# A change to a kernel

A Trainium2 kernel in raw Bass. Each change is traced through the code before it is run; then its result is given, and at the end why.

## The inputs

From the reference program:

~~~python
kernel_name = 'mk_decoder_postln_d4_seqx_r8_c3b6ec'
~~~

The reference program's inputs, by name, type and shape:

~~~text
x: float32 [8, 128, 256]
ctx_1024: float32 [8, 128, 128]
fside_BxSx2_0: float32 [8, 128, 2]
mask_BxS2_bf1: bool [8, 128]
L0_attn_Win: float32 [12320, 256]
L0_attn_Wout: float32 [256, 2048]
L0_attn_A_log: float32 [32]
L0_attn_dt_bias: float32 [32]
L0_attn_conv_w_x: float32 [32, 64, 4]
L0_attn_conv_w_b: float32 [32, 128, 4]
L0_attn_conv_w_c: float32 [32, 128, 4]
L0_xattn_Wq: float32 [256, 256]
L0_xattn_Wkv: float32 [128, 512]
L0_xattn_Wout: float32 [256, 256]
L0_xattn_bout: float32 [256]
L0_ffn_Wr: float32 [256, 8]
L0_ffn_br: float32 [8]
L0_ffn_Wd: float32 [8, 256, 16]
L0_ffn_bd: float32 [8, 16]
L0_ffn_Wu: float32 [8, 16, 256]
L0_ffn_bu: float32 [8, 256]
L1_attn_W_x: float32 [96, 256]
L1_attn_W_dt: float32 [256, 64]
L1_attn_b_dt: float32 [256]
L1_attn_A_log: float32 [256, 16]
L1_attn_D: float32 [256]
L1_xattn_Wq: float32 [256, 256]
L1_xattn_bq: float32 [256]
L1_xattn_Wk: float32 [128, 256]
L1_xattn_bk: float32 [256]
L1_xattn_Wv: float32 [128, 256]
L1_xattn_bv: float32 [256]
L1_xattn_Wkv_dca: float32 [128, 512]
L1_xattn_bkv_dca: float32 [512]
L1_xattn_qn_w: float32 [16]
L1_xattn_qn_b: float32 [16]
L1_xattn_kn_w: float32 [16]
L1_xattn_kn_b: float32 [16]
L1_xattn_kn_dca_w: float32 [16]
L1_xattn_kn_dca_b: float32 [16]
L1_xattn_Wo: float32 [256, 256]
L1_xattn_bo: float32 [256]
L1_ffn_w1: float32 [704, 256]
L1_ffn_w2: float32 [256, 704]
L1_ffn_w3: float32 [704, 256]
L2_attn_Wq: float32 [256, 256]
L2_attn_bq: float32 [256]
L2_attn_Wk: float32 [256, 256]
L2_attn_bk: float32 [256]
L2_attn_Wv: float32 [256, 256]
L2_attn_bv: float32 [256]
L2_attn_Wo: float32 [256, 256]
L2_attn_bo: float32 [256]
L2_xattn_Wq: float32 [256, 2048]
L2_xattn_Wk: float32 [128, 1024]
L2_xattn_Wv: float32 [128, 1024]
L2_xattn_Wo: float32 [2048, 256]
L2_ffn_weight: float32 [256, 256]
L2_ffn_scale: float32 [256]
L2_ffn_expert_masks: float32 [32, 256, 256]
L2_ffn_router_w: float32 [32, 256]
L3_attn_Wq: float32 [256, 256]
L3_attn_Wk: float32 [256, 256]
L3_attn_Wv: float32 [256, 256]
L3_attn_Wo: float32 [256, 256]
L3_xattn_Wq: float32 [256, 256]
L3_xattn_Wkv: float32 [128, 512]
L3_xattn_Wout: float32 [256, 256]
L3_xattn_bout: float32 [256]
L3_ffn_w_gate: float32 [704, 256]
L3_ffn_w_up: float32 [704, 256]
L3_ffn_w_down: float32 [256, 704]
L3_ffn_up_reorder_index: int32 [256]
L3_ffn_down_reorder_index: int32 [704]
~~~

## The kernel

This version passes the check below. Parts that the changes do not touch are left out, as marked.

~~~python
from collections import namedtuple
from contextlib import ExitStack
import numpy as np
import concourse.bass as bass
from concourse import mybir
F32 = mybir.dt.float32
F32R = mybir.dt.float32r
BF16 = mybir.dt.bfloat16
F16 = mybir.dt.float16
I32 = mybir.dt.int32
U16 = mybir.dt.uint16
ALU = mybir.AluOpType
ACT = mybir.ActivationFunctionType
AX = mybir.AxisListType
P = 128
B = 8
D = 256
DC = D // P
T = B * P
SSM_H = 32
# ... lines 21 to 28 left out
        self.sem = ctx.enter_context(nc.semaphore(name))
        self.base = 0
        self.here = 0
    def up(self, trips=1):
        self.here += trips
        return self.sem
    def at(self, n):
        return n + (self.base + CREDIT + 1)
# ... lines 37 to 39 left out
class Chain:
    def __init__(self, nc, ctx, name):
        self.sem = ctx.enter_context(nc.semaphore(name))
        self.n = 0
        self.loop = None
    def then(self, eng, ins):
        self.n += 1
        ins.then_inc(self.sem, 1)
        eng.wait_ge(self.sem, self.n if self.loop is None else self.loop + self.n)
    def enter(self, i, per_trip):
        self.before, self.per_trip = self.n, per_trip
        self.loop = i * per_trip
    def leave(self, trips):
        assert self.n - self.before == self.per_trip, (self.n - self.before, self.per_trip)
        self.n = self.before + trips * self.per_trip
        self.loop = None
def rows(a):
    k = a.shape[0] // P
    return a.reshape(k, P, -1).transpose(1, 0, 2).reshape(P, -1)
def tall(a):
    out = np.zeros((-(-a.shape[0] // P) * P, a.shape[1]), a.dtype)
    out[:a.shape[0]] = a
    return out
def padded(a):
# ... lines 64 to 69 stand in the diff
def column(v):
    return np.asarray(v).reshape(-1, P).T
def swap_pairs(w):
    n = w.shape[1]
    return w.reshape(w.shape[0], n // 2, 2)[:, :, ::-1].reshape(w.shape[0], n)
def pack_rope_attention(i, pre):
    wq, wkv = i[pre + "Wq"], i[pre + "Wkv"]
    wk, wv = wkv[:, :D], wkv[:, D:]
    return [("wq", rows(wq)), ("wq_swapped", rows(swap_pairs(wq))), ("wk", wk), ("wk_swapped", swap_pairs(wk)),
            ("wv", wv), ("wo", rows(i[pre + "Wout"])), ("bo", everywhere(i[pre + "bout"]))]
def pack_self_attention(i, pre, bias):
    out = [("wq", rows(i[pre + "Wq"].T)), ("wk", rows(i[pre + "Wk"].T)), ("wv", rows(i[pre + "Wv"].T)),
           ("wo", rows(i[pre + "Wo"].T))]
    if bias:
        out += [("bq", column(i[pre + "bq"])), ("bk", column(i[pre + "bk"])), ("bv", everywhere(i[pre + "bv"])),
                ("bo", everywhere(i[pre + "bo"]))]
# ... lines 86 to 88 left out
def pack(i, name):
    pre = name + "_"
    if name in ("L0_xattn", "L3_xattn"):
        return pack_rope_attention(i, pre)
    if name in ("L2_attn", "L3_attn"):
        return pack_self_attention(i, pre, name == "L2_attn")
    if name == "L0_attn":
        return [("wo", rows(i[pre + "Wout"].T)), ("w_dt", rows(i[pre + "Win"][-SSM_H:].T)), ("a_log", everywhere(i[pre + "A_log"])),
                ("dt_bias", everywhere(i[pre + "dt_bias"])),
                ("conv", np.stack([ssm_tiles(i[pre + "conv_w_x"], i[pre + "conv_w_b"], i[pre + "conv_w_c"])[h] for h in range(SSM_H // 2)], 1)
                 .reshape(P, -1))]
    if name == "L1_xattn":
        H, hd = 16, 16
        heads = lambda a: a.reshape(-1, H, 2 * hd)
        keys = lambda a: heads(a)[:, :, :hd].reshape(-1, D)
        values = lambda a: heads(a)[:, :, hd:].reshape(-1, D)
        w = np.concatenate([i[pre + "Wk"], i[pre + "Wv"]], axis=1)
        b = np.concatenate([i[pre + "bk"], i[pre + "bv"]])[None]
        w_dca, b_dca = i[pre + "Wkv_dca"], i[pre + "bkv_dca"][None]
        n = P - DCA
        none = np.zeros((1, D), b.dtype)
        by_token = lambda first, rest: np.concatenate([np.repeat(first, n, axis=0), np.repeat(rest, DCA, axis=0)])
        norm = [(k, np.tile(i[pre + k], P // hd)[:, None]) for k in ("qn_w", "qn_b", "kn_w", "kn_b", "kn_dca_w", "kn_dca_b")]
        return [("wq", rows(i[pre + "Wq"])), ("bq", everywhere(i[pre + "bq"])), ("wk", keys(w)), ("wv", values(w)),
                ("wk_dca", w_dca[:, :D]), ("wv_dca", w_dca[:, D:]), ("bk", by_token(keys(b), b_dca[:, :D])),
                ("bv", np.concatenate([by_token(values(b), none), by_token(none, b_dca[:, D:])], axis=1)),
                ("wo", rows(i[pre + "Wo"])), ("bo", everywhere(i[pre + "bo"])), *norm]
    if name == "L2_xattn":
        by_head = lambda a: a.reshape(a.shape[0], -1, P).transpose(2, 1, 0).reshape(P, -1)
        return [("wq", by_head(i[pre + "Wq"])), ("wk", by_head(i[pre + "Wk"])), ("wv", by_head(i[pre + "Wv"])), ("wo", rows(i[pre + "Wo"]))]
    if name == "L0_ffn":
# ... lines 120 to 126 stand in the diff
        return [("wx_dt", rows(wx[:, :RANK])), ("wx_bc", rows(np.concatenate([bc, bc, bc], axis=1))), ("w_dt", i[pre + "W_dt"].T),
                ("b_dt", column(i[pre + "b_dt"])), ("a_log", rows(i[pre + "A_log"])), ("d", column(i[pre + "D"]))]
    if name == "L1_ffn":
        return [("up", np.concatenate([rows(i[pre + "w1"].T), rows(i[pre + "w3"].T)], axis=1)),
                ("down", rows(tall(i[pre + "w2"].T)))]
    if name == "L2_ffn":
        return [("router", rows(i[pre + "router_w"].T)), ("weight", rows(i[pre + "weight"].T)), ("scale", everywhere(i[pre + "scale"]))]
    if name == "L3_ffn":
        return [("gate", rows(tall(i[pre + "w_gate"]))), ("up", rows(tall(i[pre + "w_up"]))), ("down", rows(i[pre + "w_down"])),
                ("count", everywhere(np.arange(HID, dtype=np.float32)))]
    return []
def ssm_tiles(x, b, c):
    n = SSM_H // 2
    x = x.reshape(n, 1, P, -1)
    b, c = b.reshape(n, 2, P, -1), c.reshape(n, 2, P, -1)
    return np.concatenate([x, b, c], axis=1).transpose(0, 2, 1, 3)
def ssm_weights(w):
    n = SSM_H // 2
    wx, wz, wb, wc, _ = np.split(w, np.cumsum([SSM_H * 64, SSM_H * 64, SSM_H * P, SSM_H * P]))
    tiles = ssm_tiles(wx, wb, wc).transpose(0, 3, 2, 1).reshape(n, D, 5 * P)
    z = wz.reshape(n, P, D).transpose(0, 2, 1)
    tiles = np.concatenate([tiles, np.zeros_like(z)], axis=2).reshape(n, DC, P, 2, 3 * P).transpose(0, 3, 2, 1, 4)
    return tiles, wz.T.reshape(DC, P, 4, 4 * P).transpose(2, 1, 0, 3)
# ... lines 150 to 181 left out
    at, out = 0, {}
# ... lines 183 to 204 left out
class Program:
    def __init__(self, nc, dram, layouts, out, ctx):
        self.nc, self.dram, self.layouts, self.out = nc, dram, layouts, out
        sb = lambda name, shape, dt=F32: ctx.enter_context(nc.sbuf_tensor(name, shape, dt))
        self.psum = ctx.enter_context(nc.psum_tensor("psum", [P, 8 * 512], F32))
        self.bank = [self.psum[:, n * 512:(n + 1) * 512] for n in range(8)]
# ... lines 211 to 225 left out
    def c(self, name):
        at, n = self.layouts["const"][0][name]
        return self.const[:, at:at + n]
    def c16(self, name):
        at, n = CONST16[name]
        return self.const16[:, at:at + n]
    def w(self, name):
        at, n = self.layouts[SUBLAYERS[self.sub]][0][name]
        return self.arena[self.sub % 2][:, at:at + n]
    def wc(self, name, chunks):
        return self.w(name).rearrange("p (k n) -> p k n", k=chunks)
# ... lines 237 to 248 left out
    def _(sync):
        for sig in p.signals.values():
            sync.sem_inc(sig.sem, CREDIT)
def load_inputs(p, x, const):
    nc, s = p.nc, p.s
    with nc.Block(no_gpsimd_drain=True) as block:
        @block.sync
        def _(sync):
            for dst, src in ((p.X[:, :, :], x), (p.const[:, :], const)):
                sync.dma_start(dst, src).then_inc(s.loaded.up(16), 16)
            n = p.layouts[SUBLAYERS[p.sub]][1]
            if n:
                sync.dma_start(p.arena[p.sub % 2][:, :n], p.dram[SUBLAYERS[p.sub]]).then_inc(s.loaded.up(16), 16)
            sync.wait_ge(s.loaded.sem, s.loaded.at(s.loaded.here - 1))
# ... lines 263 to 267 left out
            nc.vector.tensor_copy(p.c16("ident"), p.c("ident"))
# ... lines 269 to 279 left out
        def _(pe):
            for b in range(B):
                for c in range(DC):
                    ins = nc.tensor.transpose(p.bank[b // 2][:, (b % 2 * DC + c) * P:(b % 2 * DC + c + 1) * P],
                                              p.X[:, b, c * P:(c + 1) * P], p.c("ident"))
                if b % 2:
                    ins.then_inc(s.xT_psum.up(), 1)
        @block.scalar
        def _(act):
            for j in range(B // 2):
                act.wait_ge(s.xT_psum.sem, s.xT_psum.at(j))
                xT_out(nc.scalar.copy, p, j, p.bank[j])
    p.close()
def xT_out(copy, p, j, bank):
    dst = p.XT[:, :, 2 * j * P:(2 * j + 2) * P].rearrange("p c (b t) -> p b c t", b=2)
    return copy(dst, bank[:, :].rearrange("p (b c t) -> p b c t", b=2, c=DC))
def epilogue(p, O=None, y=None, bias=None, last=False):
    nc, s, bank = p.nc, p.s, p.bank
    with ExitStack() as ctx, nc.Block(no_gpsimd_drain=True) as block:
        sb = lambda name, shape, dt=F32: ctx.enter_context(nc.sbuf_tensor(f"{name}_{p.sub}", shape, dt))
        OT = sb("OT", [P, B, DC, P]) if O is not None else None
# ... lines 301 to 304 left out
        added = sb("added", [P, B, D]) if y is not None or O is not None else None
        J = B // 2
        @block.sync
        def _(sync):
            if p.weights_total is not None:
                sync.wait_ge(s.weights_loaded.sem, p.weights_total)
            if last:
                for j in range(J):
                    sync.wait_ge(s.x_ready.sem, s.x_ready.at(j))
                    sync.dma_start(p.out[:, 2 * j:2 * j + 2, :], p.X[:, 2 * j:2 * j + 2, :]).then_inc(s.stored.up(16), 16)
                sync.wait_ge(s.stored.sem, s.stored.at(s.stored.here - 1))
        @block.tensor
        def _(pe):
            for j in range(J + 1):
                if O is not None and j < J:
                    for b in (2 * j, 2 * j + 1):
                        for c in range(DC):
                            k = b % 2 * DC + c
                            ins = nc.tensor.transpose(bank[4 + j][:, k * P:(k + 1) * P], O[:, b, c * P:(c + 1) * P],
                                                      p.c("ident"))
                    ins.then_inc(s.oT_psum.up(), 1)
# ... lines 326 to 339 stand in the diff
                    pe.wait_ge(s.x_ready.sem, s.x_ready.at(j))
                    for b in (2 * j, 2 * j + 1):
                        for c in range(DC):
                            k = b % 2 * DC + c
                            ins = nc.tensor.transpose(bank[4 + j][:, k * P:(k + 1) * P], p.X[:, b, c * P:(c + 1) * P],
                                                      p.c("ident"))
                    ins.then_inc(s.xT_psum.up(), 1)
        @block.scalar
        def _(act):
            if O is not None:
                for j in range(J):
                    act.wait_ge(s.oT_psum.sem, s.oT_psum.at(j))
                    nc.scalar.copy(OT[:, 2 * j:2 * j + 2, :, :].rearrange("p b c t -> p (b c t)"), bank[4 + j][:, :]
                                   ).then_inc(s.oT_ready.up(), 1)
            for j in range(J + 2):
# ... lines 355 to 358 left out
                if j >= 2 and not last:
                    act.wait_ge(s.xT_psum.sem, s.xT_psum.at(j - 2))
                    xT_out(nc.scalar.copy, p, j - 2, bank[4 + j - 2])
# ... lines 362 to 388 left out
        def _(pool):
            if bias is not None:
                both = bias.rearrange("p (o n) -> p o n", o=1).broadcast_to([P, 2, D])
                for j in range(J):
                    nc.gpsimd.tensor_tensor(p.X[:, 2 * j:2 * j + 2, :], p.X[:, 2 * j:2 * j + 2, :], both, ALU.add
                                            ).then_inc(s.bias_added.up(), 1)
# ... lines 395 to 400 left out
        for kind, _, eng in kinds:
# ... lines 402 to 413 left out
def project(p, QT, KT, V, rope, cross, scale, biased, heads):
    nc, s, bank = p.nc, p.s, p.bank
# ... lines 416 to 423 left out
    tiles = Tiles(p, kinds)
    with ExitStack() as ctx, nc.Block(no_gpsimd_drain=True) as block:
# ... lines 426 to 431 left out
        def _(pool):
            nc.gpsimd.memset(by_head[:, :, :, 0, hd], 1.0)
            nc.gpsimd.memset(V[:, :, heads * (hd + 1):], 0.0)
        @block.sync
        def _(sync):
            p.load_next(sync)
# ... lines 438 to 455 left out
        def _(act):
            for n, name, k in tiles.of("act"):
                act.wait_ge(s.tile_ready.sem, s.tile_ready.at(n))
                if name == "wv":
                    ins = nc.scalar.copy(values(k), of_head(bank[n % 8][:, :]))
                else:
                    dst = (QT if name == "wq" else KT)[:, k[0], k[1] * 512:(k[1] + 1) * 512]
                    ins = nc.scalar.mul(dst, bank[n % 8][:, :], scale if name == "wq" else 1.0)
                ins.then_inc(s.tile_out_act.up(), 1)
        @block.vector
        def _(dve):
            for n, name, k in tiles.of("dve"):
# ... lines 468 to 476 left out
                dst = (QT if name[:2] == "wq" else KT)[:, k[0], half]
# ... lines 478 to 490 left out
def attend(p, QT, KT, V, O, heads, causal=False, parts=((0, P),), beside=None):
    nc, s, bank = p.nc, p.s, p.bank
# ... lines 493 to 502 left out
    with ExitStack() as ctx, nc.Block(no_gpsimd_drain=True) as block:
        sb = lambda name, shape, dt=F32: ctx.enter_context(nc.sbuf_tensor(f"{name}_{p.sub}", shape, dt))
# ... lines 505 to 515 left out
        half = sb("half", [P, 2, D]) if np_ == 2 else None
# ... lines 517 to 521 left out
        group = lambda r: slice(32 * r, 32 * r + 32)
        @block.sync
        def _(sync):
            sync.dma_start(pick_bits[:, :], p.dram["pick"][:, (np_ - 1) * 4 * P:np_ * 4 * P]).then_inc(s.loaded.up(16), 16)
        @block.gpsimd
        def _(pool):
            nc.gpsimd.memset(pieces[:, :, :], 0.0).then_inc(s.values_spread.up(), 1)
            for b in range(B):
# ... lines 530 to 533 left out
                for c in range(DC):
                    ins = nc.gpsimd.tensor_tensor(K1[:, b % 2, c, :, :], KT[:, c:c + 1, t].broadcast_to([P, per_row, P]),
                                                  within.rearrange("p (h o) -> p h o", o=1).broadcast_to([P, per_row, P]), ALU.mult)
                    ins.then_inc(s.operands_ready.up(), 1)
# ... lines 538 to 542 left out
        def _(pe):
            def score(u, r):
                b, c0 = u // per_b, (u % per_b) * span
                if r == 0:
                    pe.wait_ge(s.operands_ready.sem, s.operands_ready.at(b * DC + c0 + span - 1))
# ... lines 548 to 560 left out
                    ins = nc.tensor.matmul(score_bank(r)[:, :], p.c16("ident"), p.c16("after_row"), start=False, stop=True)
                ins.then_inc(s.scores_ready.up(), 1)
            def turn_limits(u):
                pe.wait_ge(s.limits_ready.sem, s.limits_ready.at(u))
                nc.tensor.transpose(turned, pieces[:, u % 2, :], p.c16("ident")).then_inc(s.limitsT_psum.up(), 1)
# ... lines 566 to 577 left out
                        nc.tensor.matmul(exponents[r][:, :], p.c16("ident"), p.c16("before_row"), start=False, stop=False)
# ... lines 579 to 607 left out
                        ins = nc.tensor.transpose(turned_bank(k)[:, slot * P:(slot + 1) * P], heads_read[:, u % 2, k, slot, :], p.c("ident"))
# ... lines 609 to 635 left out
        def _(act):
            nc.scalar.preload_act_table(ACT.Exp)
            def copy_read(u):
                for k in range(np_):
# ... lines 640 to 642 left out
                    nc.scalar.copy(heads_read[:, u % 2, k, :, :].rearrange("p h q -> p (h q)"), raw_bank(k)[:, :]).then_inc(s.read_copied.up(), 1)
            for u in range(U + 2):
                if u < U:
                    act.wait_ge(s.limitsT_psum.sem, s.limitsT_psum.at(u))
                    nc.scalar.copy(piecesT[:, u % 2, :], turned).then_inc(s.limitsT_ready.up(), 1)
                if u >= 2 and np_ == 1:
                    copy_read(u - 2)
                if u < U:
# ... lines 651 to 653 left out
                    for k in range(2):
                        nc.scalar.activation(PT[:, u % 2, 2 * k:2 * k + 2, :, :].rearrange("p r h q -> p (r h q)"),
                                             p.psum[:, (2 + 2 * k) * 512:(4 + 2 * k) * 512], ACT.Exp).then_inc(s.probs_ready.up(), 1)
# ... lines 657 to 705 left out
    nc, s, bank = p.nc, p.s, p.bank
    with ExitStack() as ctx, nc.Block(no_gpsimd_drain=True) as block:
        sb = lambda name, shape, dt=F32: ctx.enter_context(nc.sbuf_tensor(name, shape, dt))
# ... lines 709 to 712 left out
        def _(sync):
            sync.dma_start(position[:, :], pos).then_inc(s.loaded.up(16), 16)
            sync.dma_start(p.ctxT[:, :], ctxT).then_inc(s.weights_loaded.up(16), 16)
            sync.wait_ge(s.weights_loaded.sem, s.weights_loaded.at(15))
        @block.tensor
        def _(pe):
            pe.wait_ge(s.loaded.sem, s.loaded.at(15))
            for half in range(2):
                ins = nc.tensor.matmul(bank[half][:, :], p.c("angle")[0:2, :], position[:, half * 512:(half + 1) * 512],
                                       start=True, stop=True)
            ins.then_inc(s.tile_ready.up(), 1)
# ... lines 724 to 737 left out
        def _(act):
            act.wait_ge(s.x_ready.sem, s.x_ready.at(0))
            nc.scalar.activation(p.sin[:, :], angle[:, :], ACT.Sin)
            nc.scalar.activation(p.cos[:, :], turns[:, :], ACT.Sin, bias=p.tiny[:, 2:3], scale=-1.0)
    p.close()
def attention_sublayer(p, heads, rope=False, cross=False, biased=False, causal=False):
    nc = p.nc
    with ExitStack() as ctx:
        sb = lambda name, shape, dt=F32: ctx.enter_context(nc.sbuf_tensor(f"{name}_{p.sub}", shape, dt))
        QT, KT, V = sb("QT", [P, DC, T]), sb("KT", [P, DC, T]), sb("V", [P, B, D + heads + 32])
        O = sb("O", [P, B, D])
# ... lines 749 to 751 left out
def two_part_attention(p):
    nc, s, bank = p.nc, p.s, p.bank
    H, hd = 16, 16
    n_main = P - DCA
    with ExitStack() as ctx:
        sb = lambda name, shape, dt=F32: ctx.enter_context(nc.sbuf_tensor(f"{name}_{p.sub}", shape, dt))
        QT, KT, V = sb("QT", [P, DC, T]), sb("KT", [P, DC, T]), sb("V", [P, B, 2 * (D + H) + 32])
        O = sb("O", [P, B, D])
        ternary = p.ternary
        with ExitStack() as inner:
# ... lines 762 to 771 left out
            with nc.Block(no_gpsimd_drain=True) as block:
                @block.sync
                def _(sync):
                    p.load_next(sync)
                @block.gpsimd
                def _(pool):
# ... lines 778 to 784 left out
                    nc.gpsimd.tensor_copy(token(ctx_dca)[:, :, n_main:], token(p.ctxT)[:, :, n_main:]
                                          ).then_inc(s.operands_ready.up(), 1)
                @block.tensor
                def _(pe):
                    wq = p.wc("wq", DC)
                    for n, (kind, k) in enumerate(tiles):
                        if n >= 8:
                            pe.wait_ge(s.tile_out_dve.sem, s.tile_out_dve.at(n - 8))
                        if kind == "k" and k == 0:
                            pe.wait_ge(s.operands_ready.sem, s.operands_ready.at(0))
                        for b in ((k,) if kind == "v" else (2 * k, 2 * k + 1)):
                            t = slice(b * P, (b + 1) * P)
                            dst = bank[n % 8][:, b % 2 * D:(b % 2 + 1) * D]
# ... lines 798 to 824 left out
            with nc.Block(no_gpsimd_drain=True) as block:
                @block.vector
                def _(dve):
# ... lines 828 to 849 left out
                    for j in range(B // 2):
                        dve.wait_ge(s.xT_psum.sem, s.xT_psum.at(B // 2 + j))
                        dst, src = transposed(1, j)
# ... lines 853 to 857 left out
                def _(act):
# ... lines 859 to 868 left out
                    for j in range(B // 2):
                        act.wait_ge(s.xT_psum.sem, s.xT_psum.at(j))
                        dst, src = transposed(0, j)
# ... lines 872 to 883 left out
                                ins = nc.tensor.transpose(bank[n][:, at * P:(at + 1) * P], raw[k][:, b, c * P:(c + 1) * P], p.c("ident"))
# ... lines 885 to 888 left out
def grouped_attention(p):
    nc, s, bank = p.nc, p.s, p.bank
    H, KV = 16, 8
    G = H // 4
    N = B * G
    with ExitStack() as ctx:
        sb = lambda name, shape, dt=F32: ctx.enter_context(nc.sbuf_tensor(name, shape, dt))
# ... lines 896 to 905 left out
        sums = sb("sums_g", [P, 2, 4])
# ... lines 907 to 909 left out
        OT = sb("OT_g", [P, 2, 4, P])
# ... lines 911 to 916 left out
        wo = p.wc("wo", H)
# ... lines 918 to 922 left out
        with nc.Block(no_gpsimd_drain=True) as block:
            @block.sync
            def _(sync):
                sync.dma_start(mask_u8[:, :], p.dram["mask_columns"]).then_inc(s.loaded.up(16), 16)
                sync.dma_start(row_u8[:, :], p.dram["mask_row"]).then_inc(s.loaded.up(16), 16)
                sync.dma_start(values[:, :, :], p.dram["ctx_rows"]).then_inc(s.loaded.up(16), 16)
            @block.gpsimd
            def _(pool):
                pool.wait_ge(s.loaded.sem, s.loaded.at(47))
                p.pool_chain.then(pool, nc.gpsimd.tensor_copy(mask[:, :], mask_u8[:, :]))
                nc.gpsimd.tensor_scalar(neg_row[:, :], row_u8[:, :], 1.0, -NEG, ALU.subtract, ALU.mult).then_inc(s.masked_ready.up(), 1)
                nc.gpsimd.tensor_tensor(values[:, :, :], values[:, :, :], mask[:, :].rearrange("p (b o) -> p b o", o=1).broadcast_to([P, B, P]), ALU.mult
                                        ).then_inc(s.operands_ready.up(), 1)
            @block.tensor
            def _(pe):
# ... lines 938 to 944 left out
                pe.wait_ge(s.operands_ready.sem, s.operands_ready.at(0))
# ... lines 946 to 954 left out
            def _(act):
                nc.scalar.copy(XT_hi[:, :, :], p.XT[:, :, :]).then_inc(s.x_ready.up(), 1)
                for j in range(H // 2):
                    act.wait_ge(s.tile_ready.sem, s.tile_ready.at(j))
                    nc.scalar.activation(M[:, 0, 2 * j:2 * j + 2, :, :].rearrange("p h c n -> p (h c n)"), bank[j][:, :], ACT.Copy, scale=scale
                                         ).then_inc(s.tile_out_act.up(), 1)
                for j in range(0, H // 2, 2):
                    act.wait_ge(s.tile_ready.sem, s.tile_ready.at(H // 2 + j))
                    nc.scalar.copy(onward[:, 2 * j:2 * j + 2, :].rearrange("p h n -> p (h n)"), bank[j][:, :])
# ... lines 964 to 976 left out
        with nc.Block(no_gpsimd_drain=True) as block:
            @block.sync
            def _(sync):
                p.load_next(sync)
                for n, (at, cols, _, _, _) in enumerate(fp8.jobs):
                    if n >= 2:
                        sync.wait_ge(s.wq_ready.sem, s.wq_ready.at(n - 2))
                    sync.dma_start(stage[:, n % 2, :cols], p.dram["L3_ffn"][:, at:at + cols]).then_inc(staged[n % 2].up(16), 16)
# ... lines 985 to 1014 left out
                        ins = nc.tensor.transpose(psumT[n % 2][:, h * P:(h + 1) * P], probs[:, n % 2, h, :], p.c("ident"))
# ... lines 1016 to 1044 left out
            def _(act):
                nc.scalar.preload_act_table(ACT.Exp)
                for n in range(N + 3):
# ... lines 1048 to 1055 left out
                    if n >= 3:
# ... lines 1057 to 1059 left out
                        nc.scalar.copy(OT[:, (n - 3) % 2, :, :].rearrange("p h t -> p (h t)"), psumO[(n - 3) % 2][:, :]).then_inc(s.oT_ready.up(), 1)
# ... lines 1061 to 1111 left out
        sb = lambda name, shape, dt=F32: ctx.enter_context(p.nc.sbuf_tensor(name, shape, dt))
        where = p.layouts["L3_ffn"][0]
        self.jobs, self.at, total = [], [], 0
# ... lines 1115 to 1128 left out
    then = lambda ins: p.dve_chain.then(dve, ins)
# ... lines 1130 to 1135 left out
def quantise_x(p, dve, fp8, xq, xtop, xby, xback, v, big, inv):
    nc = p.nc
    then = lambda ins: p.dve_chain.then(dve, ins)
# ... lines 1139 to 1146 left out
    for lo in (0, 4):
# ... lines 1148 to 1151 left out
        dst = xq[:, rows_, :].rearrange("p b n -> p (b n)")
# ... lines 1153 to 1159 left out
        sb = lambda name, shape, dt=F32: ctx.enter_context(p.nc.sbuf_tensor(name, shape, dt))
# ... lines 1161 to 1163 left out
        self.sums, self.scale, self.inv = sb("abs_sums", [P, 3]), sb("weight_scale", [P, 3]), sb("weight_inv", [P, 3])
        sub = SUBLAYERS.index("L1_ffn")
        of = lambda name: p.arena[sub % 2][:, p.layouts["L1_ffn"][0][name][0]:sum(p.layouts["L1_ffn"][0][name])]
# ... lines 1167 to 1173 left out
        then = lambda ins: self.p.dve_chain.then(dve, ins)
# ... lines 1175 to 1180 left out
def fp8_weights(p, up16, down16, spread, then_x):
    nc, s, bank = p.nc, p.s, p.bank
    jobs, top = p.fp8.jobs, p.fp8.top
    with ExitStack() as ctx, nc.Block(no_gpsimd_drain=True) as block:
        sb = lambda name, shape, dt=F32: ctx.enter_context(nc.sbuf_tensor(name, shape, dt))
# ... lines 1186 to 1192 left out
        def _(sync):
            sync.dma_start(index[:, :], p.dram["down_index"]).then_inc(s.loaded.up(16), 16)
        @block.vector
        def _(dve):
            then = lambda ins: p.dve_chain.then(dve, ins)
            for n, (_, _, K, _, _) in enumerate(jobs):
                nc.vector.tensor_scalar(diag[:K, n, :], p.c("ident")[:K, :], top[:K, n:n + 1], None, ALU.mult).then_inc(s.wq_ready.up(), 1)
            dve.wait_ge(s.loaded.sem, s.loaded.at(15))
            then(nc.vector.tensor_copy(indexf[:, :], index[:, :]))
            for c in range(HC):
                ins = nc.vector.tensor_scalar(perm[:KH[c], c, :], p.w("count")[:KH[c], :], indexf[:KH[c], c:c + 1], None, ALU.is_equal)
            ins.then_inc(s.operands_ready.up(), 1)
            then_x(dve)
        @block.tensor
        def _(pe):
# ... lines 1208 to 1213 left out
                    ins = nc.tensor.transpose(wide(n % 2)[:m, k * P:k * P + K], p.fp8.of(n)[:, k * P:k * P + m], p.c16("ident")[:K, :K])
                ins.then_inc(s.wT_psum.up(), 1)
            pe.wait_ge(s.wT_ready.sem, s.wT_ready.at(len(jobs) - 1))
            pe.wait_ge(s.operands_ready.sem, s.operands_ready.at(0))
# ... lines 1218 to 1240 left out
    nc, s, bank = p.nc, p.s, p.bank
    with ExitStack() as ctx:
        sb = lambda name, shape, dt=F32: ctx.enter_context(nc.sbuf_tensor(f"{name}_{p.sub}", shape, dt))
# ... lines 1244 to 1253 left out
        up = sb("up", [P, 2, HID])
# ... lines 1255 to 1270 left out
                def _(sync):
                    p.load_next(sync)
                @block.vector
                def _(dve):
                    then_x(dve)
# ... lines 1276 to 1304 left out
                            ins = nc.tensor.transpose(wide(6 + r)[:KH[c], c * P:(c + 1) * P], hq[:, r, c * P:c * P + KH[c]], p.c16("ident"))
# ... lines 1306 to 1389 left out
def state_space(p):
    nc, s, bank = p.nc, p.s, p.bank
    PAIRS, TILES, TAPS = SSM_H // 2, 5, 4
    weights_here = (s.weights0, s.weights1)
    with ExitStack() as ctx:
        sb = lambda name, shape, dt=F32: ctx.enter_context(nc.sbuf_tensor("ssm_" + name, shape, dt))
        gated = sb("gated", [P, PAIRS, T])
        at = p.layouts[SUBLAYERS[p.sub + 1]][1]
# ... lines 1398 to 1405 left out
        with ExitStack() as inner:
# ... lines 1407 to 1431 left out
            with ExitStack() as first, nc.Block(no_gpsimd_drain=True) as block:
# ... lines 1433 to 1437 left out
                def _(sync):
                    for g in range(4):
                        landed = s.loaded if g == 0 else s.weights0
                        sync.dma_start(z_raw[g].rearrange("p (c n) -> p c n", c=DC), p.dram["ssm_z"][g]).then_inc(landed.up(16), 16)
                    p.load_next(sync)
# ... lines 1443 to 1487 left out
                def _(act):
                    nc.scalar.copy(XT_hi[:, :, :], p.XT[:, :, :]).then_inc(s.x_ready.up(), 1)
                    nc.scalar.activation(a[:, :], p.w("a_log"), ACT.Exp).then_inc(s.exp_ready.up(), 1)
                    act.wait_ge(s.loaded.sem, s.loaded.at(15))
                    nc.scalar.copy(z_split[0][0][:, :], z_raw[0]).then_inc(s.hq_ready.up(), 1)
# ... lines 1493 to 1500 left out
                def _(dve):
# ... lines 1502 to 1520 left out
                    R = SSM_H
# ... lines 1522 to 1542 left out
            with nc.Block(no_gpsimd_drain=True) as block:
# ... lines 1544 to 1593 left out
                def _(pe):
# ... lines 1595 to 1598 left out
                    def step(m, r, has_a, has_b, has_next, trips):
# ... lines 1600 to 1608 left out
                        def decay_sums(pair_m, g):
                            half, head = g // 2, g % 2
                            R = 3 * SSM_H
                            to = decay_bank(g)
                            pick = lambda sign: third[:R, sign, bass.ds(pair_m * 2 + head, 1)].broadcast_to([R, P])
                            nc.tensor.matmul(to[:, :], p.c16("ident"), p.c16("before_row"), start=True, stop=False)
# ... lines 1615 to 1638 left out
                                ins = nc.tensor.transpose(bank[6 + half][:, b % 4 * P:(b % 4 + 1) * P], xs[:, b * P:(b + 1) * P], p.c("ident"))
# ... lines 1640 to 1676 left out
                def _(act):
                    def step(m, r, has_a, has_b, has_next, trips):
# ... lines 1679 to 1683 left out
                        def silu(m, r, tile):
# ... lines 1685 to 1687 left out
                            dst = xs[:, :] if tile == 0 else bc[r][tile - 1][:, :]
                            nc.scalar.activation(dst, conv[:, (r + tile) % 2, :], ACT.Silu).then_inc(s.conv_silu.up(trips), 1)
# ... lines 1690 to 1713 left out
                        if has_b:
                            act.wait_ge(s.y_part.sem, s.y_part.at(m * 4 + -1))
                            act.wait_ge(s.gated_ready.sem, s.gated_ready.at(m + -2))
                            nc.scalar.copy(y_copy[:, :], p.psum[:, 4 * 512:6 * 512]).then_inc(s.y_copied.up(trips), 1)
                            act.wait_ge(s.squares_summed.sem, s.squares_summed.at(m + -2))
                            nc.scalar.activation(square[:, :], p.psum[:, 4 * 512:6 * 512], ACT.Square).then_inc(s.square_ready.up(trips), 1)
# ... lines 1720 to 1784 left out
        zeros = sb("zeros", [P, 512], BF16)
        wo = p.wc("wo", PAIRS)
        turned = lambda n: p.psum[:, (4 + 2 * (n % 2)) * 512:(6 + 2 * (n % 2)) * 512]
        with nc.Block(no_gpsimd_drain=True) as block:
            @block.gpsimd
            def _(pool):
                two = p.c("ones").rearrange("p (o n) -> p o n", o=1).broadcast_to([P, 2, P])
                halves = lambda a: a.rearrange("p (o n) -> p o n", o=2)
                for n in range(PAIRS):
                    if n >= 2:
                        pool.wait_ge(s.pv_done.sem, s.pv_done.at(n - 2))
                    p.pool_chain.then(pool, nc.gpsimd.tensor_tensor(halves(wo_part[0][:, n % 2, :]), halves(wo[:, n, :]), two, ALU.mult))
                    nc.gpsimd.tensor_tensor(wo_part[1][:, n % 2, :], wo[:, n, :], wo_part[0][:, n % 2, :].bitcast(F32), ALU.subtract
                                            ).then_inc(s.split_ready.up(), 1)
            @block.vector
            def _(dve):
                then = lambda ins: p.dve_chain.then(dve, ins)
                nc.vector.memset(zeros[:, :], 0.0).then_inc(s.added.up(), 1)
# ... lines 1803 to 1806 left out
                def scale(n):
                    if n >= 2:
                        dve.wait_ge(s.oT_psum.sem, s.oT_psum.at(n - 2))
                    nc.vector.tensor_tensor(
                        scaled[:, n % 2, :].rearrange("p (k n) -> p k n", n=64), gated[:, n, :].rearrange("p (k n) -> p k n", n=64),
                        squares[:, n, :].rearrange("p (k o) -> p k o", o=1).broadcast_to([P, 2 * B, 64]), ALU.mult).then_inc(s.scaled_ready.up(), 1)
# ... lines 1813 to 1829 left out
                        nc.tensor.matmul(bank[b // 2][:, at:at + P], p.XT[:, c, b * P:(b + 1) * P], p.c("ident"), start=(at == 0), stop=False)
# ... lines 1831 to 1835 left out
                        ins = nc.tensor.transpose(turned(n)[:, b * P:(b + 1) * P], scaled[:, n % 2, b * P:(b + 1) * P], p.c("ident"))
# ... lines 1837 to 1850 left out
                    ins = nc.tensor.matmul(bank[j][:, :], p.c16("ident"), zeros[:, :], start=False, stop=True)
                ins.then_inc(s.y_ready.up(), 1)
            @block.scalar
            def _(act):
                act.wait_ge(s.moments_ready.sem, s.moments_ready.at(0))
                nc.scalar.activation(squares[:, :, :], squares[:, :, :], ACT.Sqrt).then_inc(s.deviation_ready.up(), 1)
                for n in range(PAIRS):
                    act.wait_ge(s.oT_psum.sem, s.oT_psum.at(n))
                    if n >= 2:
                        act.wait_ge(s.pv_done.sem, s.pv_done.at(n - 2))
                    nc.scalar.copy(scaledT[0][:, n % 2, :, :].rearrange("p b t -> p (b t)"), turned(n)).then_inc(s.oT_ready.up(), 1)
                act.wait_ge(s.y_ready.sem, s.y_ready.at(0))
                nc.scalar.copy(p.X[:, :, :].rearrange("p b n -> p (b n)"), p.psum[:, 0:4 * 512])
        p.close()
        epilogue(p, last=p.last)
def low_rank_experts(p):
    nc, s, bank = p.nc, p.s, p.bank
    E, R, K = 8, 16, 2
    BONUS = 3.0 * (1.0 - 1 / 625)
    with ExitStack() as ctx:
        sb = lambda name, shape, dt=F32: ctx.enter_context(nc.sbuf_tensor(name, shape, dt))
        logits = sb("logits", [P, B, E])
        gates = sb("gates", [P, B, E])
        small = sb("gate_small", [P, B])
        above = sb("above", [P, B, E, E])
        same = sb("same", [P, B, E, E])
# ... lines 1877 to 1887 stand in the diff
            @block.tensor
            def _(pe):
                for b in range(B):
                    for c in range(DC):
                        ins = nc.tensor.matmul(bank[0][:, b * E:(b + 1) * E], p.XT[:, c, b * P:(b + 1) * P], wr[:, c, :],
                                               start=(c == 0), stop=(c == DC - 1))
                ins.then_inc(s.tile_ready.up(), 1)
                for b in range(B):
                    for c in range(DC):
                        ins = nc.tensor.matmul(bank[1 + b // 4][:, b % 4 * P:(b % 4 + 1) * P], p.XT[:, c, b * P:(b + 1) * P], wd[:, c, :],
# ... lines 1898 to 1905 stand in the diff
                    ins = nc.tensor.transpose(bank[5 + b // 4][:, b % 4 * P:(b % 4 + 1) * P], h[:, b, :], p.c("ident"))
                ins.then_inc(s.hT_psum.up(), 1)
            @block.scalar
            def _(act):
# ... lines 1910 to 1916 stand in the diff
            def _(dve):
                then = lambda ins: p.dve_chain.then(dve, ins)
                dve.wait_ge(s.tile_ready.sem, s.tile_ready.at(0))
                then(nc.vector.tensor_tensor(logits[:, :, :], bank[0][:, :B * E].rearrange("p (b e) -> p b e", b=B),
                                             row("br").broadcast_to([P, B, E]), ALU.add))
                then(nc.vector.tensor_scalar(logits[:, :, :], logits[:, :, :], BONUS, None, ALU.add))
                then(nc.vector.tensor_reduce(small[:, :], logits[:, :, :], AX.X, ALU.max))
                nc.vector.tensor_tensor(logits[:, :, :], logits[:, :, :], over_last(small[:, :]), ALU.subtract
                                        ).then_inc(s.dt_ready.up(), 1)
                dve.wait_ge(s.exp_ready.sem, s.exp_ready.at(0))
# ... lines 1927 to 1938 stand in the diff
                then(nc.vector.tensor_reduce(rank[:, :, :], same[:, :, :, :], AX.X, ALU.add))
# ... lines 1940 to 1958 stand in the diff
    E = 32
    mask_loaded = (s.mask_loaded0, s.mask_loaded1, s.mask_loaded2, s.mask_loaded3)
    with ExitStack() as ctx:
        sb = lambda name, shape, dt=F32: ctx.enter_context(nc.sbuf_tensor(name, shape, dt))
        x16 = sb("x16", [P, 2, DC, T], F16)
        ternary = sb("ternary", [P, DC * D], F16)
        gates = sb("gates32", [P, E, B])
        acc = sb("acc32", [P, B, D])
        mask = sb("expert_mask", [P, 4, DC * D])
        expert = sb("expert", [P, 2, DC, D], F16)
        gate = sb("gate_now", [P, 2, B])
        over_last = lambda a: a.rearrange("p (b o) -> p b o", o=1).broadcast_to([P, B, E])
        with ExitStack() as inner, nc.Block(no_gpsimd_drain=True) as block:
            sb2 = lambda name, shape, dt=F32: inner.enter_context(nc.sbuf_tensor(name, shape, dt))
            logits = sb2("logits32", [P, B, E])
            probs = sb2("probs32", [P, B, E])
# ... lines 1975 to 1977 left out
            router = p.wc("router", DC)
            @block.sync
            def _(sync):
                p.load_next(sync)
            @block.tensor
            def _(pe):
                for b in range(B):
                    for c in range(DC):
                        ins = nc.tensor.matmul(bank[0][:, b * E:(b + 1) * E], p.XT[:, c, b * P:(b + 1) * P], router[:, c, :],
                                               start=(c == 0), stop=(c == DC - 1))
                ins.then_inc(s.tile_ready.up(), 1)
            @block.scalar
            def _(act):
                act.wait_ge(s.dt_ready.sem, s.dt_ready.at(0))
                nc.scalar.activation(probs[:, :, :], logits[:, :, :], ACT.Exp).then_inc(s.exp_ready.up(), 1)
            @block.vector
            def _(dve):
# ... lines 1995 to 1998 left out
                nc.vector.tensor_tensor(logits[:, :, :], scores, over_last(top[:, :]), ALU.subtract).then_inc(s.dt_ready.up(), 1)
# ... lines 2000 to 2020 left out
            def _(sync):
                with sync.Fori(0, trips) as i:
                    for r in range(4):
                        sync.wait_ge(s.expert_ready.sem, s.expert_ready.at(i * 4 + (r - 4)))
                        sync.dma_start(mask[:, r, :], p.dram["expert_masks"][bass.ds(i * 4 + r, 1), :, :, :].rearrange(
                            "o p c n -> (o p) (c n)")).then_inc(mask_loaded[r].up(16 * trips), 16)
# ... lines 2027 to 2051 left out
            def _(dve):
                with dve.Fori(0, trips) as i:
                    for r in range(4):
                        e = i * 4 + r
                        for b in range(B):
                            dve.wait_ge(s.product_ready.sem, s.product_ready.at(e * B + b))
                            dve.wait_ge(s.product_taken.sem, s.product_taken.at(e * B + (b - B)))
                            nc.vector.scalar_tensor_tensor(acc[:, b, :], bank[b][:, :D], gate[:, r % 2, b:b + 1], acc[:, b, :],
                                                           ALU.mult, ALU.add).then_inc(s.product_taken.up(trips), 1)
# ... lines 2061 to 2063 left out
            def _(dve):
                scale = p.w("scale").rearrange("p (o n) -> p o n", o=1).broadcast_to([P, B, D])
                p.dve_chain.then(dve, nc.vector.tensor_tensor(acc[:, :, :], acc[:, :, :], scale, ALU.mult))
                nc.vector.tensor_tensor(p.X[:, :, :], p.X[:, :, :], acc[:, :, :], ALU.add)
        p.close()
        epilogue(p, last=p.last)
def selective_scan(p):
    nc, s, bank = p.nc, p.s, p.bank
    with ExitStack() as ctx:
        sb = lambda name, shape, dt=F32: ctx.enter_context(nc.sbuf_tensor(name, shape, dt))
# ... lines 2074 to 2087 left out
        with ExitStack() as inner, nc.Block(no_gpsimd_drain=True) as block:
# ... lines 2089 to 2092 left out
            def _(sync):
                p.load_next(sync)
# ... lines 2095 to 2114 left out
                        nc.tensor.matmul(bank[2 * c + half][:, :], p.c("ident"), read[:, 0, c, cols(half)], start=True, stop=False)
            @block.gpsimd
            def _(pool):
                nc.gpsimd.tensor_copy(selector[:, :, :], p.c("third")[:96, :2 * NS].rearrange("p (n o) -> p n o", o=1).broadcast_to([96, 2 * NS, P])
                                      )
                nc.gpsimd.tensor_tensor(read[:, 0, :, :], p.XT[:, :, :], p.w("d").rearrange("p (c o) -> p c o", o=1).broadcast_to([P, DC, T]),
                                        ALU.mult).then_inc(s.selector_ready.up(), 1)
            @block.scalar
            def _(act):
                then = lambda ins: p.act_chain.then(act, ins)
                act.wait_ge(s.tile_ready.sem, s.tile_ready.at(0))
                nc.scalar.copy(dt_in[:, :], p.psum[:RANK, 0:T]).then_inc(s.dt_ready.up(), 1)
                then(nc.scalar.activation(a[:, :, :].rearrange("p c n -> p (c n)"), p.w("a_log"), ACT.Exp))
                then(nc.scalar.mul(a[:, :, :], a[:, :, :], -1.0))
                softplus_act(p, act, state[:, :, :])
                nc.scalar.preload_act_table(ACT.Exp)
# ... lines 2131 to 2151 left out
        with nc.Block(no_gpsimd_drain=True) as block:
            trips = NS // 2
            @block.gpsimd
            def _(pool):
                with pool.Fori(0, trips) as i:
                    for r in range(2):
                        n = i * 2 + r
                        for c in range(DC):
                            if c == 0:
                                pool.wait_ge(s.b_ready.sem, s.b_ready.at(n))
                            pool.wait_ge(s.state_ready.sem, s.state_ready.at(n * 2 + (c - 2)))
                            nc.gpsimd.tensor_tensor(fed[:, c, :], dtx[:, c, :], b_all[:, r, :], ALU.mult).then_inc(s.input_ready.up(trips), 1)
# ... lines 2164 to 2178 left out
                            ins = nc.tensor.matmul(bank[2 * c + half][:, :], p.c("ident"), read[:, r, c, cols(half)], start=False, stop=False)
# ... lines 2180 to 2193 left out
                        ins = nc.tensor.matmul(bank[2 * c + half][:, :], p.c("ident"), p.XT[:, c, cols(half)], start=False, stop=True)
                ins.then_inc(s.y_ready.up(), 1)
            @block.scalar
            def _(act):
                with act.Fori(0, trips) as i:
                    for r in range(2):
# ... lines 2200 to 2202 left out
                        nc.scalar.copy(b_all[:, r, :], p.psum[:, 4 * 512:6 * 512]).then_inc(s.b_ready.up(trips), 1)
# ... lines 2204 to 2231 left out
            def _(pe):
                for b in range(B):
                    for c in range(DC):
                        k = b % 2 * DC + c
                        ins = nc.tensor.transpose(bank[b // 2][:, k * P:(k + 1) * P], xy[:, c, b * P:(b + 1) * P], p.c("ident"))
                    if b % 2:
                        ins.then_inc(s.xT_psum.up(), 1)
            @block.scalar
            def _(act):
                for j in range(B // 2):
                    act.wait_ge(s.xT_psum.sem, s.xT_psum.at(j))
                    nc.scalar.copy(p.X[:, 2 * j:2 * j + 2, :].rearrange("p b n -> p (b n)"), bank[j][:, :])
# ... lines 2244 to 2260 left out
    then = lambda ins: p.dve_chain.then(dve, ins)
# ... lines 2262 to 2316 left out
~~~

## The check

Each version is built for the chip and then run in the instruction-level simulator with its race detector on. The run must end, and the outputs must be finite and agree with the reference within bounds. A version can fail by a data race, a semaphore race, a deadlock, NaN or inf, wrong values, a read of memory that it has not written, or a refusal by the build. The simulator fills memory that was never written with NaN and refuses most reads of bytes that still belong to an earlier tile.

## Change 1, to the kernel above

~~~diff
--- before.py
+++ after.py
@@ -64,6 +64,8 @@
     out = np.zeros((P, a.shape[1]), a.dtype)
     out[:a.shape[0]] = a
     return out
+def four_rows(a):
+    return np.concatenate([np.concatenate([a, np.zeros((32 - len(a), a.shape[1]), a.dtype)])] * 4)
 def everywhere(v):
     v = np.asarray(v).reshape(1, -1)
     return np.broadcast_to(v, (P, v.shape[1]))
@@ -120,7 +122,7 @@
         E, _, R = i[pre + "Wd"].shape
         return [("wr", rows(i[pre + "Wr"])), ("br", everywhere(i[pre + "br"])),
                 ("wd", rows(i[pre + "Wd"].transpose(1, 0, 2).reshape(D, E * R))), ("bd", everywhere(i[pre + "bd"])),
-                ("wu", i[pre + "Wu"].reshape(E * R, D)), ("bu", i[pre + "bu"])]
+                ("wu", i[pre + "Wu"].reshape(E * R, D)), ("bu", four_rows(i[pre + "bu"]))]
     if name == "L1_attn":
         wx = i[pre + "W_x"].T
         bc = wx[:, RANK:]
@@ -326,14 +328,13 @@
                 if j and (O is not None or y is not None):
                     if O is not None:
                         pe.wait_ge(s.oT_ready.sem, s.oT_ready.at(j - 1))
-                    for b in (2 * j - 2, 2 * j - 1):
-                        dst = bank[j - 1][:, b % 2 * D:(b % 2 + 1) * D]
-                        if y is not None:
-                            ins = y(b, dst)
-                        else:
-                            wo = p.wc("wo", DC)
+                    if y is not None:
+                        ins = y(j - 1, bank[j - 1])
+                    else:
+                        wo = p.wc("wo", DC)
+                        for b in (2 * j - 2, 2 * j - 1):
                             for c in range(DC):
-                                ins = nc.tensor.matmul(dst, OT[:, b, c, :], wo[:, c, :], start=(c == 0), stop=(c == DC - 1))
+                                ins = nc.tensor.matmul(bank[j - 1][:, b % 2 * D:(b % 2 + 1) * D], OT[:, b, c, :], wo[:, c, :], start=(c == 0), stop=(c == DC - 1))
                     ins.then_inc(s.y_ready.up(), 1)
             if not last:
                 for j in range(J):
@@ -1877,11 +1878,15 @@
         rank = sb("rank", [P, B, E])
         h = sb("h_experts", [P, B, E * R])
         hT = sb("hT_experts", [P, B, P])
-        gatesT = sb("gatesT", [E, T])
+        spaced = sb("gates_spaced", [P, B, 32])
+        gatesT = sb("gatesT", [P, 2, P])
         wr, wd = p.wc("wr", DC), p.wc("wd", DC)
         over_last = lambda a: a.rearrange("p (b o) -> p b o", o=1).broadcast_to([P, B, E])
         row = lambda name: p.w(name).rearrange("p (o n) -> p o n", o=1)
         with nc.Block(no_gpsimd_drain=True) as block:
+            @block.gpsimd
+            def _(pool):
+                nc.gpsimd.memset(spaced[:, :, :], 0.0).then_inc(s.operands_ready.up(), 1)
             @block.sync
             def _(sync):
                 p.load_next(sync)
@@ -1898,8 +1903,9 @@
                                                start=(c == 0), stop=(c == DC - 1))
                 ins.then_inc(s.tile_ready.up(), 1)
                 pe.wait_ge(s.gates_ready.sem, s.gates_ready.at(0))
-                for b in range(B):
-                    ins = nc.tensor.transpose(bank[3 + b // 4][:E, b % 4 * P:(b % 4 + 1) * P], gates[:, b, :], p.c("ident"))
+                for half in range(2):
+                    ins = nc.tensor.transpose(bank[3][:, half * P:(half + 1) * P], spaced[:, 4 * half:4 * half + 4, :].rearrange("p b e -> p (b e)"),
+                                              p.c("ident"))
                 ins.then_inc(s.hT_psum.up(), 1)
                 pe.wait_ge(s.h_ready.sem, s.h_ready.at(0))
                 for b in range(B):
@@ -1910,7 +1916,7 @@
                 act.wait_ge(s.dt_ready.sem, s.dt_ready.at(0))
                 nc.scalar.activation(gates[:, :, :], logits[:, :, :], ACT.Exp).then_inc(s.exp_ready.up(), 1)
                 act.wait_ge(s.hT_psum.sem, s.hT_psum.at(0))
-                nc.scalar.copy(gatesT[:, :], p.psum[:E, 3 * 512:5 * 512])
+                nc.scalar.copy(gatesT[:, :, :].rearrange("p h t -> p (h t)"), bank[3][:, :2 * P])
                 act.wait_ge(s.hT_psum.sem, s.hT_psum.at(1))
                 nc.scalar.copy(hT[:, :, :].rearrange("p b t -> p (b t)"), p.psum[:, 5 * 512:7 * 512])
             @block.vector
@@ -1927,12 +1933,10 @@
                 then(nc.vector.tensor_reduce(small[:, :], gates[:, :, :], AX.X, ALU.add))
                 then(nc.vector.reciprocal(small[:, :], small[:, :]))
                 then(nc.vector.tensor_tensor(gates[:, :, :], gates[:, :, :], over_last(small[:, :]), ALU.mult))
-                for b in range(B):
-                    other = gates[:, b, :].rearrange("p (o e) -> p o e", o=1).broadcast_to([P, E, E])
-                    own = gates[:, b, :].rearrange("p (e o) -> p e o", o=1).broadcast_to([P, E, E])
-                    nc.vector.tensor_tensor(above[:, b, :, :], other, own, ALU.is_gt)
-                    ins = nc.vector.tensor_tensor(same[:, b, :, :], other, own, ALU.is_equal)
-                then(ins)
+                other = gates[:, :, :].rearrange("p b (o e) -> p b o e", o=1).broadcast_to([P, B, E, E])
+                own = gates[:, :, :].rearrange("p b (e o) -> p b e o", o=1).broadcast_to([P, B, E, E])
+                nc.vector.tensor_tensor(above[:, :, :, :], other, own, ALU.is_gt)
+                then(nc.vector.tensor_tensor(same[:, :, :, :], other, own, ALU.is_equal))
                 flat = lambda a: a[:, :, :, :].rearrange("p b e f -> p b (e f)")
                 then(nc.vector.tensor_tensor(flat(same), flat(same), p.c("earlier8").rearrange("p (o n) -> p o n", o=1).broadcast_to([P, B, E * E]), ALU.mult))
                 then(nc.vector.tensor_tensor(flat(same), flat(same), flat(above), ALU.add))
@@ -1940,19 +1944,25 @@
                 then(nc.vector.scalar_tensor_tensor(gates[:, :, :], rank[:, :, :], float(K), gates[:, :, :], ALU.is_lt, ALU.mult))
                 then(nc.vector.tensor_reduce(small[:, :], gates[:, :, :], AX.X, ALU.add))
                 then(nc.vector.reciprocal(small[:, :], small[:, :]))
-                nc.vector.tensor_tensor(gates[:, :, :], gates[:, :, :], over_last(small[:, :]), ALU.mult
+                dve.wait_ge(s.operands_ready.sem, s.operands_ready.at(0))
+                nc.vector.tensor_tensor(spaced[:, :, :E], gates[:, :, :], over_last(small[:, :]), ALU.mult
                                         ).then_inc(s.gates_ready.up(), 1)
+                then(nc.vector.tensor_tensor(gates[:, :, :], gates[:, :, :], over_last(small[:, :]), ALU.mult))
                 dve.wait_ge(s.tile_ready.sem, s.tile_ready.at(1))
-                dve.wait_ge(s.gates_ready.sem, s.gates_ready.at(0))
                 then(nc.vector.tensor_tensor(h[:, :, :], p.psum[:, 512:3 * 512].rearrange("p (b n) -> p b n", b=B),
                                              row("bd").broadcast_to([P, B, E * R]), ALU.add))
                 he = h[:, :, :].rearrange("p b (e r) -> p (b e) r", e=E)
                 nc.vector.scalar_tensor_tensor(he, he, 0.0, gates[:, :, :].rearrange("p b (e o) -> p (b e) o", o=1)
                                                .broadcast_to([P, B * E, R]), ALU.max, ALU.mult).then_inc(s.h_ready.up(), 1)
         p.close()
-        def y(b, dst):
-            nc.tensor.matmul(dst, hT[:, b, :], p.w("wu"), start=True, stop=False)
-            return nc.tensor.matmul(dst, gatesT[:, b * P:(b + 1) * P], p.w("bu")[:E, :], start=False, stop=True)
+        def y(j, bank):
+            for k in range(2):
+                nc.tensor.matmul(bank[:, k * D:(k + 1) * D], hT[:, 2 * j + k, :], p.w("wu"), start=(k == 0), stop=False)
+            for k in range(2):
+                half, q = divmod(2 * j + k, 4)
+                group = slice(32 * q, 32 * q + 32)
+                ins = nc.tensor.matmul(bank[:, k * D:(k + 1) * D], gatesT[group, half, :], p.w("bu")[group, :], start=False, stop=(k == 1))
+            return ins
         epilogue(p, y=y, last=p.last)
 def masked_experts(p):
     nc, s, bank = p.nc, p.s, p.bank
~~~

### Trace

1. Hunks in order.
- `four_rows` pads `bu` [8, 256] to 32 rows and repeats it 4 times, giving [128, 256]; `pack` uses it.
- `epilogue`: `y(j - 1, bank[j - 1])` is now called once per bank. The `OT`/`wo` branch has the same matmuls with the destination inlined.
- `low_rank_experts`: new `spaced` [P, 8, 32]; `gatesT` becomes [P, 2, P]; a Pool memset increments `operands_ready`.
- PE: 8 transposes into banks 3-4 become 2 into bank 3.
- ACT: the `gatesT` copy reads `bank[3][:, :2 * P]`.
- DVE: 16 comparisons become 2 with three free dims.
- DVE: the gates are written to `spaced` (`gates_ready`) and to `gates` (chain); the DVE wait on `gates_ready` goes, a wait on `operands_ready` comes.
- `y(j, bank)`: two full matmuls, then two on 32-row groups.

2. Packing. 8 rows plus `np.zeros((32 - 8, 256))` gives 32, times 4 gives 128. Row 32q+e is `bu[e]`, rows 32q+8..32q+31 are zero. `p.w("bu")[group, :]` therefore reads written rows for q = 0..3, provided the layout code loads all 128 rows; that code is left out.

3. Space. `spaced` adds 8·32·4 = 1024 B per partition. `gatesT` falls from T·4 = 4096 B to 2·128·4 = 1024 B. The net is 2048 B less.

4. Are all bytes of `spaced` written before the transpose? Pool runs `memset(spaced[:, :, :], 0.0)` and increments `operands_ready`. DVE executes `dve.wait_ge(s.operands_ready.sem, s.operands_ready.at(0))` before writing `spaced[:, :, :E]`, and that write increments `gates_ready`. PE waits for `s.gates_ready.at(0)`. The chain memset, DVE write, transpose closes both the overlapping write and the read of the 24 pad columns. `operands_ready` has one increment and one waited value in this block.

5. Does the DVE wait that was removed leave `gates` unordered? The multiply into `spaced` reads `gates` and `small`; `small` comes from the reciprocal inside `then`. The next instruction overwrites `gates` in place. VectorE is strict FIFO, and the Trainium skill's VectorE page has the next op not start until the pipe has emptied, so the earlier read is likely finished. That page denies such cover to a read after write, and this pair is a write after read. The new `gates` are then waited for through `then(...)` before the `h` multiply reads them. PE no longer reads `gates`, so no cross-engine reader remains. `h` is also written under `then`.

6. Comparisons. `other` has steps b=8, o=0, e=1 with counts 8, 8, 8; `own` has b=8, e=1, o=0. Each is partitions plus three free dims, and the output [P, 8, 8, 8] is dense. The tensor-tensor layout carries three 3-D patterns, so this fits. other[b, e, f] = gates[b, f] and own[b, e, f] = gates[b, e], as before. `above` is issued ahead of `same` without its own wait; it is read two chained instructions later, with the multiply on `same` in between. No shorter distance than before arises.

7. Transposes. For half = 0 the input is `spaced[:, 0:4, :]` flattened to [128, 128], and column 32·b+e becomes partition 32·b+e. The outputs are columns 0..127 and 128..255 of bank 3. Both are ahead of the single `hT_psum` increment; ACT waits for `at(0)` and copies [128, 256] into `gatesT`. Partition 32q+e, half h, token t holds the gate for b = 4h+q. The second flag clears bits in bank 3 but no data, so the first half survives. Bank 4 has neither writer nor reader in this block.

8. Indices in `y`. j=0: b=0,1 give half 0, q=0,1. j=1: b=2,3 give half 0, q=2,3. j=3: b=6,7 give half 1, q=2,3. `gatesT[group, half, :]` is [32, 128] and `p.w("bu")[group, :]` is [32, 256], both starting at 32q, so the starts match and are legal. The 24 pad rows multiply zero by zero. Values are right if the writes land.

9. Written bits in bank j. k=0 main has `start=True`: the bank's bits clear, columns 0..255 are set. k=1 main has `start=False` on columns 256..511 with clear bits, so it overwrites. The bias matmuls find set bits and add. Only k=1 carries `stop=True`; the PSUM page gives `last_mm` no effect, so the numbers do not depend on it. How the simulator treats columns 0..255 without their own stop is not shown.

10. Can the two bias matmuls touch the same bank together? For j=0 the stream is: full, full, then K=32 on partitions 0..31 into `bank[0][:, 0:256]`, then K=32 on partitions 32..63 into `bank[0][:, 256:512]`. Nothing stands between the last two. They sit in row groups 0 and 1, so the array can run them concurrently, with starts about 4 ns apart, while each streams 256 columns. Both write 128 partitions of bank 0, hence all four quadrants. The Trainium skill's PSUM page says different row tiles may not access the same bank at once, that software must synchronise them, and that disjoint columns still collide, with an error at four or more columns per matmul.

11. Does any line close that? In-order completion on PE does not prevent overlap in time. The next wait is for the next j, and `y_ready` is attached to the second of the pair. The pair for j=1 uses groups 2 and 3 in bank 1, and j=3 again 2 and 3 in bank 3, so every bank has the pattern. The passing `attend` gives each group r its own `exponents[r]`, unlike here. The old `y` used only partitions 0..7 and put a full-height matmul between bias matmuls. The question stays open as a fault.

12. Any other callers of `epilogue` with `y=` would lie in omitted lines; the printed calls in the state-space and masked-experts functions pass none. `y_ready` still counts one per j, and `ins` is set in both branches.

13. Weighing. Data flow, waits, shapes and written bits hold. What remains is the pair of unsynchronised row-tile writes into one PSUM bank, present in every one of the four trips. If the detector models the overlap of row tiles, it would report a PSUM bank conflict; if it treats PE as fully serial, the values come out right. The forecast is a bank conflict, with considerable doubt about that modelling.

Verdict before the run: it fails with a data race (chance of passing: 48 in 100).

### Result

The version failed with a data race.

~~~text
PsumBankConflict: PSUM bank conflict (core 0): PE WRITE(psum) and the earlier PE WRITE(psum) both use PSUM bank 0, partitions 0-31, and nothing orders them: the earlier instruction is PE instruction #3611 and engine PE is only synchronized with PE instructions through #3608. PSUM collision: two Tensor Engine matmuls from different row tiles (stationary operands at SBUF partitions 0 and 32, tiling mode 32x128) write the same PSUM bank quadrant (partitions 0-127 and 0-127) without ordering. The PE array runs different row tiles of one tiling mode concurrently; on trn2 this is NRT error 1004 (PSUM_COLLISION) at 4 or more fp32 columns per matmul and silently wrong sums at 1-2 columns.
Prior Instruction I-5173 :  PE Matmult out=[dt.float32@psum_set:[[4096, 128], [1, 256]]] in=[dt.float32@arena0_set+664:[[4608, 32], [1, 256]], dt.float32@gatesT_set:[[256, 32], [1, 128]]] start_tensor_calc=False stop_tensor_calc=False tile_size=(32, 128) tile_position=(0, 0) 
Current Instruction I-5174 :  PE Matmult out=[dt.float32@psum_set+256:[[4096, 128], [1, 256]]] in=[dt.float32@arena0_set+148120:[[4608, 32], [1, 256]], dt.float32@gatesT_set+8192:[[256, 32], [1, 128]]] start_tensor_calc=False stop_tensor_calc=True tile_size=(32, 128) tile_position=(32, 0)  update:S[y_ready]++1
~~~

## Trying a fix

Step 10 of the trace found this. PE #3611 and the next matmul are bank 0's two bias matmuls at tile positions (0, 0) and (32, 0). A repair must give both batches of a bank one row tile, by placing batch 2q+h in slot q of half h.

~~~diff
--- before.py
+++ after.py
@@ -1946,5 +1946,7 @@
                 then(nc.vector.reciprocal(small[:, :], small[:, :]))
                 dve.wait_ge(s.operands_ready.sem, s.operands_ready.at(0))
-                nc.vector.tensor_tensor(spaced[:, :, :E], gates[:, :, :], over_last(small[:, :]), ALU.mult
+                nc.vector.tensor_tensor(spaced[:, :, :E].rearrange("p (h q) e -> p q h e", h=2),
+                                        gates[:, :, :].rearrange("p (q h) e -> p q h e", h=2),
+                                        small[:, :].rearrange("p (q h o) -> p q h o", h=2, o=1).broadcast_to([P, B // 2, 2, E]), ALU.mult
                                         ).then_inc(s.gates_ready.up(), 1)
                 then(nc.vector.tensor_tensor(gates[:, :, :], gates[:, :, :], over_last(small[:, :]), ALU.mult))
@@ -1960,7 +1962,6 @@
                 nc.tensor.matmul(bank[:, k * D:(k + 1) * D], hT[:, 2 * j + k, :], p.w("wu"), start=(k == 0), stop=False)
             for k in range(2):
-                half, q = divmod(2 * j + k, 4)
-                group = slice(32 * q, 32 * q + 32)
-                ins = nc.tensor.matmul(bank[:, k * D:(k + 1) * D], gatesT[group, half, :], p.w("bu")[group, :], start=False, stop=(k == 1))
+                group = slice(32 * j, 32 * j + 32)
+                ins = nc.tensor.matmul(bank[:, k * D:(k + 1) * D], gatesT[group, k, :], p.w("bu")[group, :], start=False, stop=(k == 1))
             return ins
         epilogue(p, y=y, last=p.last)
~~~

Bank j now takes both bias matmuls from row tile 32j, where queue order is enough; neighbouring row tiles write different banks. Slot 4h+q holds batch 2q+h, so gatesT[32j.., k] is batch 2j+k, and bu is repeated in every group. No count or space changes. The remaining risks are the three-free-dim permuted write, whose form the comparisons already use, and the single stop per bank, which the first fault may have hidden. Chance of passing: 87 in 100.

The patched version passed the check.

The pass confirms that both bias matmuls of a bank may follow each other on one row tile, and that the permuted write to `spaced` and the single stop per bank are accepted; the patched version was not run on a chip. The patch cures the fault and adds no wait. It is not the only repair, as "must" in the try suggests: a semaphore wait between the two bias matmuls of a bank would also order them. The comparisons share the three free dims with the new write to `spaced`, but their output is dense; the run showed that the permuted write is accepted. It gives up the possible overlap of a bank's two bias matmuls, and keeps the two transposes. No other printed place shows the same slip.

## Why change 1 failed

The deciding rule stands in the message and in the Trainium skill's PSUM page: different row tiles of one tiling mode run concurrently and must not write one bank quadrant unordered, and disjoint columns do not help. Before the change, the bias matmuls all read partitions 0 to 7, hence one row tile, with a 128-row matmul between them. A chip would be harmed: the page measures error 1004 for such writes at four or more fp32 columns, and each matmul here has 256.

The trace in hindsight. Step 10 decided it. Step 11 has a false aside: "The next wait is for the next j". In this call `O` is None, so `pe.wait_ge(s.oT_ready.sem, ...)` is skipped and the `y` loop has no PE wait at all; the next printed ones are on `x_ready`, after the loop. Step 5 says the page "has the next op not start until the pipe has emptied"; the page adds that an op that is not held starts earlier. The patched version keeps that write after read on `gates`, and passed. The failing run settles the doubt in step 13: the checker does model concurrent row tiles. The pass settles step 9's question, since columns 0..255 still have no stop of their own. Step 2 rested on left-out layout lines.

To carry over. When a change splits a matmul's contraction into row groups, list for each pair of matmuls with no wait between them the row tile, given by the operands' start partition and height, and the output bank and quadrants. Writes from different row tiles of one tiling mode into the same bank quadrant need ordering, even at disjoint columns. Writes from one row tile need only queue order.
